# A change to a kernel

A Trainium2 kernel in raw Bass. Each change is traced through the code before it is run; then its result is given, and at the end why.

## The inputs

The reference program's inputs, by name, type and shape:

~~~text
x: float32 [32, 64, 1024]
cond_128: float32 [32, 128]
L0_cond_W0: float32 [128, 128]
L0_cond_b0: float32 [128]
L0_cond_W1: float32 [128, 128]
L0_cond_b1: float32 [128]
L0_cond_W2: float32 [128, 8]
L0_cond_b2: float32 [8]
L0_cond_weight: float32 [8, 64, 64, 1]
L0_cond_bias_k: float32 [8, 64]
L0_ffn_W_base: float32 [1024, 1024]
L0_ffn_gate_W: float32 [8, 1024]
L0_ffn_A: float32 [8, 8, 1024]
L0_ffn_B: float32 [8, 1024, 8]
~~~

## The kernel

This version passes the check below. Parts that the changes do not touch are left out, as marked.

~~~python
import concourse.bass as bass
from concourse import mybir
from contextlib import ExitStack
F32 = mybir.dt.float32
F32R = mybir.dt.float32r
U32 = mybir.dt.uint32
I32 = mybir.dt.int32
ACT = mybir.ActivationFunctionType
ALU = mybir.AluOpType
AX = mybir.AxisListType
P = 128
BATCH, CH, D = 32, 64, 1024
TOK = BATCH * CH
TILES = TOK // P
PAIRS = TILES // 2
KC = D // P
K = 8
E, R = 8, 8
ER = E * R
SCALING = 2.0
HID = 128
GZ = E + ER
OG = P // K // 2
NG = CH // OG
REP = P // K
AGG_BANK = 2
GS = 160
NAT = 4
G = 3
WIDTH = [364, 366, 366]
FIRST = [0, 364, 730]
NCOL = GZ + D
assert sum(WIDTH) == NCOL
SKIP = [GZ, 0, 0]
OUT0 = [0, WIDTH[0] - GZ, WIDTH[0] - GZ + WIDTH[1]]
OUTN = [WIDTH[0] - GZ, WIDTH[1], WIDTH[2]]
C_EMB, C_W0, C_W1, C_W2 = 0, 32, 160, 288
C_B0, C_B1, C_B2 = 296, 297, 298
C_MLP = 306
C_BK = 306
C_WL = C_BK + P
C_ALL = C_WL + NG * P
PC = 2
PIECES = G * KC // PC
PER_G = KC // PC
def build(nc, x, xt, wext, wn, bt, small, out):
    x_t = x.rearrange("b c h -> (b c) h").rearrange("(t p) h -> t p h", p=P)
    out_t = out.rearrange("b c h -> (b c) h").rearrange("(t p) h -> t p h", p=P)
    with ExitStack() as ctx:
        def sb(name, shape, dt=F32):
            return ctx.enter_context(nc.sbuf_tensor(name, shape, dt))
        def ps(name):
            return ctx.enter_context(nc.psum_tensor(name, [P, 512], F32))
        def sem(name):
            return ctx.enter_context(nc.semaphore(name))
# ... lines 56 to 62 left out
        w_sum = sb("w_sum", [P, NCOL])
        b_hi = sb("b_hi", [P, D], F32R)
        b_lo = sb("b_lo", [P, D], F32R)
        xt_raw = sb("xt_raw", [P, 2, D])
        xt_hi = sb("xt_hi", [P, 2, D], F32R)
        xt_lo = sb("xt_lo", [P, 2, D], F32R)
        x_nat = sb("x_nat", [P, 2, D])
# ... lines 70 to 75 left out
        bias = sb("bias", [P, TILES])
# ... lines 77 to 90 left out
        ident = sb("ident", [P, P])
# ... lines 92 to 101 left out
        weight = sb("weight", [P, 2])
        gate_a = sb("gate_a", [P, E])
        gate = sb("gate", [P, E])
        lora = sb("lora", [P, ER])
        lora_split = sb("lora_split", [P, 2, ER], F32R)
        lora_t = sb("lora_t", [P, P], F32R)
        z_ps = [ps(f"z_ps{g}") for g in range(G)]
        o_ps = [ps(f"o_ps{g}") for g in range(G)]
        t_ps = ps("t_ps")
        s_ps = ps("s_ps")
        mlp_loaded = sem("mlp_loaded")
        par_loaded = sem("par_loaded")
        bt_loaded = sem("bt_loaded")
# ... lines 115 to 117 left out
        xn_loaded = [sem("xn_loaded_even"), sem("xn_loaded_odd")]
        w_loaded = [sem(f"w_loaded{n}") for n in range(PIECES)]
        out_stored = [sem("out_stored_even"), sem("out_stored_odd")]
        consts = sem("consts")
# ... lines 122 to 124 left out
        expert_ready = sem("expert_ready")
# ... lines 126 to 137 left out
        w_hi_ready = sem("w_hi_ready")
        w_lo_ready = sem("w_lo_ready")
        g_part_ready = sem("g_part_ready")
        g_sum_mm = sem("g_sum_mm")
        g_sum_ready = sem("g_sum_ready")
        late_biased = sem("late_biased")
        wn_loaded = [sem(f"wn_loaded{n}") for n in range(NAT)]
        r_step = sem("r_step")
        diag_step = sem("diag_step")
        sum_mm = sem("sum_mm")
        sum_ready = sem("sum_ready")
        b_hi_ready = sem("b_hi_ready")
        b_lo_ready = sem("b_lo_ready")
        x_hi_ready = sem("x_hi_ready")
        x_lo_ready = sem("x_lo_ready")
        x0_hi_ready = sem("x0_hi_ready")
        x1_hi_ready = sem("x1_hi_ready")
        x01_lo_ready = sem("x01_lo_ready")
        x_biased = sem("x_biased")
        z_done = sem("z_done")
        z_hi_ready = sem("z_hi_ready")
        z_lo_ready = sem("z_lo_ready")
        blk_hi_ready = sem("blk_hi_ready")
        blk_lo_ready = sem("blk_lo_ready")
        o_done = sem("o_done")
        gate_step = sem("gate_step")
        ratio_ready = sem("ratio_ready")
        lora_t_mm = sem("lora_t_mm")
        lora_t_ready = sem("lora_t_ready")
        main_done = sem("main_done")
        evacuated = sem("evacuated")
        GATE_STEPS = 13
        Z_FIRST = [(0, 0), (1, 0), (0, 1), (0, 2), (1, 1), (1, 2)]
        agg_banks = [o_ps[1], o_ps[2], t_ps, z_ps[2]]
        def w_cols(w, g, k):
            at = KC * FIRST[g] + k * WIDTH[g]
            return w[:, at:at + WIDTH[g]]
        def piece(w, n):
            g, q = n // PER_G, n % PER_G
            at = KC * FIRST[g] + q * PC * WIDTH[g]
            return w[:, at:at + PC * WIDTH[g]]
        def x_half(half):
            return slice(half * D // 2, (half + 1) * D // 2)
        def z_at(t, g):
            return o_ps[0] if isinstance(t, int) and (t, g) == (0, 0) else z_ps[g]
        def z_place(t, g):
            if isinstance(t, int) and (t, g) in Z_FIRST:
                return Z_FIRST.index((t, g)) + 1
            return G * t + g + 1
        def z_cols(z, g):
            return z[:, FIRST[g]:FIRST[g] + WIDTH[g]]
        block = ctx.enter_context(nc.Block())
        @block.sync
        def _(sp):
            def load_xt(t, parity):
                sp.dma_start(xt_raw[:, parity, :], xt[t]).then_inc(xt_loaded[parity], 16)
            def load_xn(t, parity):
                sp.dma_start(x_nat[:, parity, :], x_t[t]).then_inc(xn_loaded[parity], 16)
            sp.dma_start(par[:, 0:C_MLP], small[:, 0:C_MLP]).then_inc(mlp_loaded, 16)
            def load_x01(t, half):
                cols = x_half(half)
                sp.dma_start(xt_raw[:, t, cols], xt[t][:, cols]).then_inc((x0_loaded, x1_loaded)[t][half], 16)
            def load_w(n):
                sp.dma_start(piece(w_raw, n), piece(wext, n)).then_inc(w_loaded[n], 16)
# ... lines 202 to 208 left out
            load_w(3)
            sp.dma_start(par[:, C_MLP:C_ALL], small[:, C_MLP:C_ALL]).then_inc(par_loaded, 16)
            for n in range(PER_G, PIECES):
                load_w(n)
            for half in range(2):
                sp.dma_start(out_sb[half * ER:(half + 1) * ER, 0, :], bt).then_inc(bt_loaded, 16)
            sp.wait_ge(x01_lo_ready, 3)
            load_xt(2, 0)
            load_xn(0, 0)
            load_xn(1, 1)
            def load_wn(n):
                sp.dma_start(w_nat[:, n % NAT, :], wn[n * P:(n + 1) * P, :]).then_inc(wn_loaded[n % NAT], 16)
            for n in range(NAT):
                load_wn(n)
            sp.wait_ge(x01_lo_ready, 4)
            load_xt(3, 1)
            for n in range(NAT, KC):
                sp.wait_ge(r_step, n - NAT + 1)
                load_wn(n)
            def step(j, parity, load_t=True, load=True, keep=False):
                t = 2 * j + parity
                if load_t:
                    sp.wait_ge(x_lo_ready, t - 2)
                    load_xt(t + 1, 1 - parity)
                sp.wait_ge(evacuated, G * t)
                if not keep:
                    sp.dma_start(out_t[t - 1], out_sb[:, 1 - parity, :]).then_inc(out_stored[1 - parity], 16)
                if load:
                    load_xn(t + 1, 1 - parity)
            step(0, 1, load_t=False, keep=True)
            step(1, 0, load_t=False, keep=True)
            sp.wait_ge(x_lo_ready, 1)
            load_xt(4, 0)
            for t in range(2):
# ... lines 243 to 257 left out
        def _(pool):
            nc.gpsimd.memset(ones[:, :], 1.0).then_inc(consts, 1)
            nc.gpsimd.memset(ones_r[:, :].bitcast(F32), 1.0).then_inc(ones_ready, 1)
            nc.gpsimd.memset(ident32[:, :], 0.0).then_inc(consts, 1)
            nc.gpsimd.memset(group_mask[:, :], 1.0).then_inc(consts, 1)
            nc.gpsimd.memset(ident[:, :], 0.0).then_inc(consts, 1)
            nc.gpsimd.memset(ones_32[:, :], 1.0).then_inc(ones32_ready, 1)
            nc.gpsimd.memset(blk_hi[:, :, :].bitcast(U32), 0).then_inc(zeros_ready, 1)
            nc.gpsimd.memset(blk_lo[:, :, :].bitcast(U32), 0).then_inc(zeros_ready, 1)
            pool.wait_ge(consts, 4)
            nc.gpsimd.affine_select(out=ident32[:, :], in_=ident32[:, :], compare_op=ALU.not_equal, fill=1.0,
                                    base=0, pattern=[[-1, BATCH]], channel_multiplier=1).then_inc(consts, 1)
            nc.gpsimd.affine_select(out=group_mask[:, :], in_=group_mask[:, :], compare_op=ALU.is_ge, fill=0.0,
                                    base=0, pattern=[[-K, REP]], channel_multiplier=1).then_inc(consts, 1)
            pool.wait_ge(consts, 6)
            nc.gpsimd.affine_select(out=group_mask[:, :], in_=group_mask[:, :], compare_op=ALU.is_ge, fill=0.0,
                                    base=K - 1, pattern=[[K, REP]], channel_multiplier=-1).then_inc(consts, 1)
            nc.gpsimd.affine_select(out=ident[:, :], in_=ident[:, :], compare_op=ALU.not_equal, fill=1.0,
                                    base=0, pattern=[[-1, P]], channel_multiplier=1).then_inc(consts, 1)
            nc.gpsimd.iota(expert_i[:, :], pattern=[[1, E]], base=0, channel_multiplier=0).then_inc(consts, 1)
            pool.wait_ge(consts, 9)
            nc.gpsimd.tensor_copy(expert_no[:, :], expert_i[:, :]).then_inc(expert_ready, 1)
            def x_low(t, parity):
                pool.wait_ge(x_hi_ready, t)
                nc.gpsimd.tensor_tensor(xt_lo[:, parity, :], xt_raw[:, parity, :],
                                        xt_hi[:, parity, :].bitcast(F32), ALU.subtract).then_inc(x_lo_ready, 1)
            def diagonal(n):
                pool.wait_ge(r_step, n + 1)
                nc.gpsimd.tensor_scalar(r_diag[:, n, :], ident[:, :], r_col[:, n:n + 1], None,
                                        ALU.mult).then_inc(diag_step, 1)
            pool.wait_ge(consts, 8)
            for n in range(4):
                diagonal(n)
            x_low(2, 0)
            for n in range(4, KC):
                diagonal(n)
            x_low(3, 1)
            with pool.Fori(2, PAIRS) as j:
                x_low(2 * j, 0)
                x_low(2 * j + 1, 1)
        @block.scalar
        def _(act):
            def x1_high(half):
                cols = x_half(half)
                act.wait_ge(x1_loaded[half], 16)
                nc.scalar.activation(xt_hi[:, 1, cols], xt_raw[:, 1, cols],
                                     ACT.Copy).then_inc((x1_hi_ready, x_hi_ready)[half], 1)
            def x_high(j, parity, first=False):
                t = 2 * j + parity
                act.wait_ge(xt_loaded[parity], j * 16)
                act.wait_ge(z_done, z_place(0, G - 1) if first else G * (t - 1))
                nc.scalar.activation(xt_hi[:, parity, :], xt_raw[:, parity, :], ACT.Copy).then_inc(x_hi_ready, 1)
            def w_high(n):
                act.wait_ge(w_loaded[n], 16)
                nc.scalar.activation(piece(w_hi, n), piece(w_raw, n), ACT.Copy).then_inc(w_hi_ready, 1)
            def z_high(t, g, first=False):
                act.wait_ge(z_done, z_place(t, g))
                if not first:
                    act.wait_ge(o_done, G * (t - 1) + g + 1)
                nc.scalar.activation(z_cols(z_hi, g), z_at(t, g)[:, 0:WIDTH[g]], ACT.Copy).then_inc(z_hi_ready, 1)
            def block_high(t, parity, first=False):
                if not first:
                    act.wait_ge(o_done, G * (t - 1))
                for s in range(2):
                    rows = slice(CH * s, CH * (s + 1))
                    nc.scalar.activation(blk_hi[rows, parity, rows],
                                         agg[rows, bass.ds(t, 1), :].rearrange("p t c -> p (t c)"),
                                         ACT.Copy).then_inc(blk_hi_ready, 1)
            def row_sum(n):
                act.wait_ge(wn_loaded[n % NAT], 16 * (n // NAT + 1))
                nc.scalar.activation(w_nat[:, n % NAT, :], w_nat[:, n % NAT, :], ACT.Copy,
                                     accum_out=r_col[:, n:n + 1]).then_inc(r_step, 1)
            def sum_copy(h):
                act.wait_ge(sum_mm, h + 1)
                cols = x_half(h)
                nc.scalar.activation(w_sum[:, GZ + cols.start:GZ + cols.stop], s_ps[:, :],
                                     ACT.Copy).then_inc(sum_ready, 1)
            def step(j, parity, last=False, sums=False):
                t = 2 * j + parity
                z_high(t - 1, 2)
                act.wait_ge(lora_t_mm, t)
                nc.scalar.activation(lora_t[:, :], t_ps[:, 0:P], ACT.Copy).then_inc(lora_t_ready, 1)
                if sums:
                    sum_copy(0)
                if not last:
                    x_high(j + parity, 1 - parity)
                z_high(t, 0)
                block_high(t, parity)
                if last:
                    ratio_exp(t)
                    z_high(t, 1)
                else:
                    z_high(t, 1)
                    ratio_exp(t)
            def ratio_exp(t):
                act.wait_ge(gate_step, GATE_STEPS * t + 3)
                nc.scalar.activation(ratio[:, 0:1], top[:, 0:1], ACT.Exp, bias=top[:, 1:2],
                                     scale=-1.0).then_inc(ratio_ready, 1)
# ... lines 356 to 372 left out
            for g in range(NG // AGG_BANK):
                act.wait_ge(agg_mm, g + 1)
                n = AGG_BANK * OG
                src = agg_banks[g][:, 0:n * TILES].rearrange("p (o t) -> p t o", o=n)
                nc.scalar.activation(agg[:, :, n * g:n * (g + 1)], src, ACT.Copy).then_inc(agg_ready, 1)
            act.wait_ge(zeros_ready, 2)
            act.wait_ge(agg_ready, NG // AGG_BANK)
            block_high(0, 0, first=True)
            for n in range(2 * PER_G + 1, PIECES):
                w_high(n)
            z_high(0, 1, first=True)
            act.wait_ge(g_sum_mm, 1)
            nc.scalar.activation(w_sum[:, 0:GZ], s_ps[:, GS:GS + GZ], ACT.Copy).then_inc(g_sum_ready, 1)
            act.wait_ge(consts, 8)
            nc.scalar.activation(ident_r[:, :], ident[:, :], ACT.Copy).then_inc(ident_ready, 1)
            ratio_exp(0)
            act.wait_ge(bt_loaded, 32)
            nc.scalar.activation(b_hi[:, :], out_sb[:, 0, :], ACT.Copy).then_inc(b_hi_ready, 1)
            z_high(0, 2, first=True)
            x_high(1, 0, first=True)
            z_high(1, 0)
            row_sum(0)
            act.wait_ge(lora_t_mm, 1)
            nc.scalar.activation(lora_t[:, :], t_ps[:, 0:P], ACT.Copy).then_inc(lora_t_ready, 1)
            block_high(1, 1, first=True)
            row_sum(1)
            z_high(1, 1)
            row_sum(2)
            row_sum(3)
            ratio_exp(1)
# ... lines 403 to 408 left out
            step(1, 1)
            with act.Fori(2, PAIRS - 1) as j:
                step(j, 0)
                step(j, 1)
            step(PAIRS - 1, 0)
            step(PAIRS - 1, 1, last=True)
            act.wait_ge(lora_t_mm, TILES)
            nc.scalar.activation(lora_t[:, :], t_ps[:, 0:P], ACT.Copy).then_inc(lora_t_ready, 1)
            z_high(TILES - 1, 2)
        @block.vector
        def _(dve):
            def x_low(t, half):
                cols = x_half(half)
                nc.vector.tensor_tensor(xt_lo[:, t, cols], xt_raw[:, t, cols],
                                        xt_hi[:, t, cols].bitcast(F32), ALU.subtract).then_inc(x01_lo_ready, 1)
            def w_low(n):
                dve.wait_ge(w0_hi_ready if n == 0 else w_hi_ready, max(n, 1))
                nc.vector.tensor_tensor(piece(w_lo, n), piece(w_raw, n), piece(w_hi, n).bitcast(F32),
                                        ALU.subtract).then_inc(w_lo_ready, 1)
            def z_low(t, g):
                dve.wait_ge(z_hi_ready, G * t + g + 1)
                nc.vector.tensor_tensor(z_cols(z_lo, g), z_at(t, g)[:, 0:WIDTH[g]], z_cols(z_hi, g).bitcast(F32),
                                        ALU.subtract).then_inc(z_lo_ready, 1)
            def block_low(t, parity):
                dve.wait_ge(blk_hi_ready, 2 * t + 2)
                for s in range(2):
                    rows = slice(CH * s, CH * (s + 1))
                    nc.vector.tensor_tensor(blk_lo[rows, parity, rows],
                                            agg[rows, bass.ds(t, 1), :].rearrange("p t c -> p (t c)"),
                                            blk_hi[rows, parity, rows].bitcast(F32),
                                            ALU.subtract).then_inc(blk_lo_ready, 1)
            def x_bias(j, parity, cols=slice(0, D)):
                t = 2 * j + parity
                dve.wait_ge(xn_loaded[parity], (j + 1) * 16)
                nc.vector.scalar_tensor_tensor(x_nat[:, parity, cols], w_sum[:, GZ + cols.start:GZ + cols.stop],
                                               bias[:, bass.ds(t, 1)], x_nat[:, parity, cols],
                                               ALU.mult, ALU.add).then_inc(x_biased, 1)
            def gating(t):
                base = GATE_STEPS * t
                dve.wait_ge(o_done, G * t + 1)
                nc.vector.scalar_tensor_tensor(logits[:, :], w_sum[:, 0:E], bias[:, bass.ds(t, 1)],
                                               o_ps[0][:, 0:E], ALU.mult, ALU.add).then_inc(gate_step, 1)
                dve.wait_ge(gate_step, base + 1)
                nc.vector.scalar_tensor_tensor(z_a[:, :], w_sum[:, E:GZ], bias[:, bass.ds(t, 1)],
                                               o_ps[0][:, E:GZ], ALU.mult, ALU.add).then_inc(gate_step, 1)
                nc.vector.max(top[:, :], logits[:, :]).then_inc(gate_step, 1)
                dve.wait_ge(ratio_ready, t + 1)
                nc.vector.tensor_scalar(denom[:, :], ratio[:, :], 1.0, 1.0 / SCALING,
                                        ALU.add, ALU.mult).then_inc(gate_step, 1)
                nc.vector.max_index(top_at[:, :], top[:, :], logits[:, :]).then_inc(gate_step, 1)
                dve.wait_ge(gate_step, base + 4)
                nc.vector.reciprocal(weight[:, 0:1], denom[:, :]).then_inc(gate_step, 1)
                dve.wait_ge(gate_step, base + 5)
                nc.vector.tensor_tensor(onehot[:, :, :], expert_no[:, None, :].to_broadcast([P, 2, E]),
                                        top_at[:, 0:2, None].to_broadcast([P, 2, E]),
                                        ALU.is_equal).then_inc(gate_step, 1)
                dve.wait_ge(gate_step, base + 6)
                nc.vector.tensor_tensor(weight[:, 1:2], weight[:, 0:1], ratio[:, :],
                                        ALU.mult).then_inc(gate_step, 1)
                dve.wait_ge(gate_step, base + 7)
                nc.vector.tensor_scalar(gate_a[:, :], onehot[:, 0, :], weight[:, 0:1], None,
                                        ALU.mult).then_inc(gate_step, 1)
                dve.wait_ge(gate_step, base + 9)
                nc.vector.scalar_tensor_tensor(gate[:, :], onehot[:, 1, :], weight[:, 1:2], gate_a[:, :],
                                               ALU.mult, ALU.add).then_inc(gate_step, 1)
                dve.wait_ge(gate_step, base + 10)
                nc.vector.tensor_tensor(lora[:, :].rearrange("p (e r) -> p e r", r=R),
                                        z_a[:, :].rearrange("p (e r) -> p e r", r=R),
                                        gate[:, :, None].to_broadcast([P, E, R]),
                                        ALU.mult).then_inc(gate_step, 1)
                dve.wait_ge(gate_step, base + 11)
                nc.vector.tensor_copy(lora_split[:, 0, :], lora[:, :]).then_inc(gate_step, 1)
                dve.wait_ge(gate_step, base + 12)
                nc.vector.tensor_tensor(lora_split[:, 1, :], lora[:, :], lora_split[:, 0, :].bitcast(F32),
                                        ALU.subtract).then_inc(gate_step, 1)
            def add_out(j, parity, first=False, groups=range(G), early=False):
                t = 2 * j + parity
                if early:
                    dve.wait_ge(xn_loaded[parity], 16)
                else:
                    dve.wait_ge(x_biased, t - 1)
                if not first:
                    dve.wait_ge(out_stored[parity], j * 16)
                for g in groups:
                    cols = slice(OUT0[g], OUT0[g] + OUTN[g])
                    dve.wait_ge(main_done, G * t + g + 1)
                    nc.vector.tensor_tensor(out_sb[:, parity, cols], o_ps[g][:, SKIP[g]:SKIP[g] + OUTN[g]],
                                            x_nat[:, parity, cols], ALU.add).then_inc(evacuated, 1)
            def late_bias(t):
                nc.vector.scalar_tensor_tensor(out_sb[:, t, :], w_sum[:, GZ:NCOL], bias[:, t:t + 1], out_sb[:, t, :],
                                               ALU.mult, ALU.add).then_inc(late_biased, 1)
            def step(j, parity, early=False, last=False):
                t = 2 * j + parity
                z_low(t - 1, 2)
                if not early:
                    x_bias(j, parity)
                z_low(t, 0)
                block_low(t, parity)
                add_out(j - 1 + parity, 1 - parity, first=early, early=early)
                if early:
                    z_low(t, 1)
                    gating(t)
                    dve.wait_ge(sum_ready, 2)
                    late_bias(0)
                    dve.wait_ge(evacuated, 2 * G)
                    late_bias(1)
                    x_bias(j, parity)
                elif last:
                    gating(t)
                    z_low(t, 1)
                else:
                    z_low(t, 1)
                    gating(t)
            def x0_high(half):
                cols = x_half(half)
                dve.wait_ge(x0_loaded[half], 16)
                nc.vector.tensor_copy(xt_hi[:, 0, cols], xt_raw[:, 0, cols]).then_inc(x0_hi_ready, 1)
                dve.wait_ge(x0_hi_ready, half + 1)
            x0_high(0)
            x_low(0, 0)
# ... lines 529 to 552 left out
            for s in range(2):
                rows = slice(CH * s, CH * (s + 1))
                att_s = att_t[rows, :].rearrange("p (t s) -> p t s", s=2)[:, :, s]
                nc.vector.tensor_tensor(att_diag[rows, :, :],
                                        group_mask[rows, OG * s:OG * (s + 1), None].to_broadcast([CH, OG, TILES]),
                                        att_s[:, None, :].to_broadcast([CH, OG, TILES]),
                                        ALU.mult).then_inc(diag_ready, 1)
            nc.vector.tensor_reduce(g_part[:, :],
                                    w_raw[:, 0:KC * WIDTH[0]].rearrange("p (k c) -> p c k", k=KC)[:, 0:GZ, :],
                                    AX.X, ALU.add).then_inc(g_part_ready, 1)
            for n in range(PER_G, 2 * PER_G):
                w_low(n)
            dve.wait_ge(bias_mm, 1)
            for s in range(2):
                rows = slice(CH * s, CH * (s + 1))
                src = s_ps[rows, 128:128 + BATCH].rearrange("p (t s) -> p t s", s=2)[:, :, s]
                nc.vector.tensor_copy(bias[rows, :], src).then_inc(bias_ready, 1)
            z_low(0, 0)
            w_low(2 * PER_G)
            block_low(0, 0)
            for n in range(2 * PER_G + 1, PIECES):
                w_low(n)
            z_low(0, 1)
            dve.wait_ge(expert_ready, 1)
            dve.wait_ge(bias_ready, 2)
            dve.wait_ge(g_sum_ready, 1)
            gating(0)
            dve.wait_ge(b_hi_ready, 1)
            nc.vector.tensor_tensor(b_lo[:, :], out_sb[:, 0, :], b_hi[:, :].bitcast(F32),
                                    ALU.subtract).then_inc(b_lo_ready, 1)
            def first_tile_out(g):
                cols = slice(OUT0[g], OUT0[g] + OUTN[g])
                dve.wait_ge(main_done, g + 1)
                nc.vector.tensor_tensor(out_sb[:, 0, cols], o_ps[g][:, SKIP[g]:SKIP[g] + OUTN[g]],
                                        x_nat[:, 0, cols], ALU.add).then_inc(evacuated, 1)
            z_low(0, 2)
            z_low(1, 0)
            block_low(1, 1)
            dve.wait_ge(xn_loaded[0], 16)
            first_tile_out(0)
            first_tile_out(1)
            z_low(1, 1)
            gating(1)
            first_tile_out(2)
            step(1, 0, early=True)
            step(1, 1)
            with dve.Fori(2, PAIRS - 1) as j:
                step(j, 0)
                step(j, 1)
            step(PAIRS - 1, 0)
            step(PAIRS - 1, 1, last=True)
            add_out(PAIRS - 1, 1, groups=range(1))
            z_low(TILES - 1, G - 1)
            add_out(PAIRS - 1, 1, groups=range(1, G - 1))
            cols = slice(OUT0[G - 1], D)
            dve.wait_ge(o_done, G * TILES)
            nc.vector.tensor_tensor(out_sb[:, 1, cols], o_ps[G - 1][:, 0:WIDTH[G - 1]], x_nat[:, 1, cols],
                                    ALU.add).then_inc(evacuated, 1)
        @block.tensor
        def _(pe):
            def z_group(t, parity, g, chunks=range(KC), by_piece=False, bank_free=False):
                if not bank_free:
                    pe.wait_ge(z_lo_ready, G * (t - 1) + g + 1)
                for k in chunks:
                    if by_piece and k % PC == 0:
                        pe.wait_ge(w_lo_ready, PER_G * g + k // PC + 1)
                    hi = xt_hi[:, parity, k * P:(k + 1) * P]
                    lo = xt_lo[:, parity, k * P:(k + 1) * P]
                    dst = z_at(t, g)[:, 0:WIDTH[g]]
                    nc.tensor.matmul(dst, hi, w_cols(w_hi, g, k), start=(k == 0), stop=False)
                    nc.tensor.matmul(dst, hi, w_cols(w_lo, g, k), start=False, stop=False)
                    last = nc.tensor.matmul(dst, lo, w_cols(w_hi, g, k), start=False, stop=(k == KC - 1))
                if k == KC - 1:
                    last.then_inc(z_done, 1)
            def o_group(t, parity, g, bank_free=False, start=True):
                pe.wait_ge(z_hi_ready, G * t + g + 1)
                if g == 0:
                    pe.wait_ge(blk_lo_ready, 2 * (t + 1))
                if not bank_free:
                    pe.wait_ge(evacuated, G * (t - 1) + g + 1)
                dst = o_ps[g][:, 0:WIDTH[g]]
                nc.tensor.matmul(dst, blk_hi[:, parity, :], z_cols(z_hi, g), start=start, stop=False,
                                 skip_group_check=True)
                nc.tensor.matmul(dst, blk_lo[:, parity, :], z_cols(z_hi, g), start=False, stop=False,
                                 skip_group_check=True)
                pe.wait_ge(z_lo_ready, G * t + g + 1)
                nc.tensor.matmul(dst, blk_hi[:, parity, :], z_cols(z_lo, g), start=False, stop=not start,
                                 skip_group_check=True).then_inc(o_done, 1)
            def lora_groups(t, groups=range(G)):
                pe.wait_ge(lora_t_ready, t + 1)
                for g in groups:
                    cols = slice(OUT0[g], OUT0[g] + OUTN[g])
                    dst = o_ps[g][:, SKIP[g]:SKIP[g] + OUTN[g]]
                    nc.tensor.matmul(dst, lora_t[:, :], b_hi[:, cols], start=False, stop=False,
                                     skip_group_check=True)
                    nc.tensor.matmul(dst, lora_t[:, :], b_lo[:, cols], start=False, stop=True,
                                     skip_group_check=True).then_inc(main_done, 1)
            def transpose_lora(t):
                pe.wait_ge(gate_step, GATE_STEPS * (t + 1))
                nc.tensor.matmul(t_ps[:, 0:P], lora_split[:, :, :].rearrange("p a c -> p (a c)"), ident_r[:, :],
                                 start=True, stop=True).then_inc(lora_t_mm, 1)
            def row_sums(h):
                if h > 0:
                    pe.wait_ge(sum_ready, h)
                pe.wait_ge(diag_step, 4 * (h + 1))
                nc.tensor.matmul(s_ps[:, :], ones_32[:, :],
                                 r_diag[:, 4 * h:4 * (h + 1), :].rearrange("p n c -> p (n c)"),
                                 start=True, stop=True).then_inc(sum_mm, 1)
            def step(j, parity, sums=False):
                t = 2 * j + parity
                pe.wait_ge(x_lo_ready, t - 1)
                if sums:
                    z_group(t, parity, 0, chunks=range(PC))
                    transpose_lora(t - 1)
                    z_group(t, parity, 0, chunks=range(PC, KC), bank_free=True)
                else:
                    z_group(t, parity, 0)
                o_group(t - 1, 1 - parity, 2)
                lora_groups(t - 1)
                z_group(t, parity, 1)
                o_group(t, parity, 0)
                z_group(t, parity, 2)
                if sums:
                    row_sums(1)
                o_group(t, parity, 1)
                transpose_lora(t)
            def warm(n):
                for _ in range(n):
                    nc.tensor.matmul(t_ps[:, :], ones_r[:, :], ones_r[:, None, :].to_broadcast([P, 4, P]),
                                     start=True, stop=True)
# ... lines 683 to 699 left out
            def first_z(t, q):
                pe.wait_ge(x01_lo_ready, 1 + t + 2 * (q // 2))
                z_group(t, t, 0, chunks=range(PC * q, PC * (q + 1)), by_piece=True, bank_free=True)
# ... lines 703 to 723 left out
                                      att_diag[:, :, :].rearrange("p o t -> p (o t)"), start=True, stop=True)
                if g % AGG_BANK == AGG_BANK - 1:
                    mm.then_inc(agg_mm, 1)
            z_group(0, 0, 1, by_piece=True, bank_free=True)
            pe.wait_ge(bias_ready, 2)
            pe.wait_ge(ones32_ready, 1)
            pe.wait_ge(g_part_ready, 1)
            nc.tensor.matmul(s_ps[:, GS:GS + GZ], ones_32[:, :], g_part[:, :], start=True, stop=True).then_inc(g_sum_mm, 1)
            pe.wait_ge(agg_ready, NG // AGG_BANK)
            pe.wait_ge(z_lo_ready, 1)
            o_group(0, 0, 0, bank_free=True)
            z_group(0, 0, 2, by_piece=True, bank_free=True)
            o_group(0, 0, 1, bank_free=True)
            z_group(1, 1, 1, chunks=range(KC - 2))
            pe.wait_ge(ident_ready, 1)
            transpose_lora(0)
            z_group(1, 1, 1, chunks=range(KC - 2, KC), bank_free=True)
            o_group(0, 0, 2, bank_free=True)
            pe.wait_ge(b_lo_ready, 1)
            lora_groups(0)
            z_group(1, 1, 2, chunks=range(PC))
            o_group(1, 1, 0)
            z_group(1, 1, 2, chunks=range(PC, KC), bank_free=True)
            o_group(1, 1, 1)
            pe.wait_ge(g_sum_ready, 1)
            row_sums(0)
            step(1, 0, sums=True)
            step(1, 1)
            with pe.Fori(2, PAIRS - 1) as j:
                step(j, 0)
                step(j, 1)
            step(PAIRS - 1, 0)
            t = TILES - 1
            pe.wait_ge(x_lo_ready, t - 1)
            z_group(t, 1, 0)
            o_group(t - 1, 0, 2)
# ... lines 760 to 764 left out
            o_group(t, 1, 1)
            transpose_lora(t)
            z_group(t, 1, 2, chunks=range(KC // 2, KC), bank_free=True)
            lora_groups(t, groups=range(G - 1))
            pe.wait_ge(evacuated, G * t)
            dst = o_ps[G - 1][:, 0:WIDTH[G - 1]]
            nc.tensor.matmul(dst, lora_t[:, :], b_hi[:, OUT0[G - 1]:D], start=True, stop=False,
                             skip_group_check=True)
            nc.tensor.matmul(dst, lora_t[:, :], b_lo[:, OUT0[G - 1]:D], start=False, stop=False,
                             skip_group_check=True)
            o_group(t, 1, G - 1, start=False)
def kernel(**inputs):
    import numpy as np
    import concourse.bacc as bacc
    from concourse import mybir as mb
    from concourse.bass_utils import run_bass_kernel_spmd
    a = {k: np.asarray(v) for k, v in inputs.items()}
    wt = np.concatenate([a["L0_ffn_gate_W"], a["L0_ffn_A"].reshape(ER, D), a["L0_ffn_W_base"]], axis=0).T
    wt = wt.reshape(KC, P, NCOL).transpose(1, 0, 2)
    wext = np.concatenate([wt[:, :, f:f + n].reshape(P, KC * n) for f, n in zip(FIRST, WIDTH)], axis=1)
    bt = a["L0_ffn_B"].transpose(0, 2, 1).reshape(ER, D)
    small = np.zeros((P, C_ALL), np.float32)
    small[:, C_EMB:C_EMB + BATCH] = a["cond_128"].T
    small[:, C_W0:C_W0 + HID] = a["L0_cond_W0"]
    small[:, C_W1:C_W1 + HID] = a["L0_cond_W1"]
    small[:, C_W2:C_W2 + K] = a["L0_cond_W2"]
    small[:, C_B0] = a["L0_cond_b0"]
    small[:, C_B1] = a["L0_cond_b1"]
    small[0, C_B2:C_B2 + K] = a["L0_cond_b2"]
    for s in range(2):
        small[0:K, C_BK + CH * s:C_BK + CH * (s + 1)] = a["L0_cond_bias_k"]
    wl = a["L0_cond_weight"].reshape(K, NG, OG, CH).transpose(2, 0, 1, 3).reshape(CH, NG, CH)
    for s in range(2):
        view = small[CH * s:CH * (s + 1), C_WL:C_ALL]
        for g in range(NG):
            view[:, P * g + CH * s:P * g + CH * (s + 1)] = wl[:, g]
    xt = a["x"].reshape(TILES, P, KC, P).transpose(0, 3, 2, 1).reshape(TILES, P, D)
    nc = bacc.Bacc("TRN2", target_bir_lowering=False, num_devices=1)
    arrays = {"x_in": a["x"], "xt_in": xt, "wext_in": wext, "wn_in": a["L0_ffn_W_base"], "bt_in": bt, "small_in": small}
    arrays = {k: np.ascontiguousarray(v) for k, v in arrays.items()}
    aps = [nc.dram_tensor(k, v.shape, mb.dt.from_np(v.dtype), kind="ExternalInput").ap() for k, v in arrays.items()]
    out = nc.dram_tensor("out_0", (BATCH, CH, D), mb.dt.float32, kind="ExternalOutput").ap()
    build(nc, *aps, out)
    r = run_bass_kernel_spmd(nc, [arrays], core_ids=[0])
    return r.results[0]["out_0"]
~~~

## The check

Each version is built for the chip and then run in the instruction-level simulator with its race detector on. The run must end, and the outputs must be finite and agree with the reference within bounds. A version can fail by a data race, a semaphore race, a deadlock, NaN or inf, wrong values, a read of memory that it has not written, or a refusal by the build. The simulator fills memory that was never written with NaN and refuses most reads of bytes that still belong to an earlier tile.

## Change 1, to the kernel above

~~~diff
--- before.py
+++ after.py
@@ -25,7 +25,9 @@
 REP = P // K
 AGG_BANK = 2
 GS = 160
-NAT = 4
+TS = 256
+ROW_HI, ROW_LO = 64, 96
+NAT = 3
 G = 3
 WIDTH = [364, 366, 366]
 FIRST = [0, 364, 730]
@@ -105,6 +107,10 @@
         lora = sb("lora", [P, ER])
         lora_split = sb("lora_split", [P, 2, ER], F32R)
         lora_t = sb("lora_t", [P, P], F32R)
+        lora_b = sb("lora_b", [P, P], F32R)
+        bias_row = sb("bias_row", [P, TILES, P])
+        bias_t_hi = sb("bias_t_hi", [TILES, P], F32R)
+        bias_t_lo = sb("bias_t_lo", [TILES, P], F32R)
         z_ps = [ps(f"z_ps{g}") for g in range(G)]
         o_ps = [ps(f"o_ps{g}") for g in range(G)]
         t_ps = ps("t_ps")
@@ -141,6 +147,13 @@
         g_sum_mm = sem("g_sum_mm")
         g_sum_ready = sem("g_sum_ready")
         late_biased = sem("late_biased")
+        bias_t_mm = sem("bias_t_mm")
+        bias_t_hi_ready = sem("bias_t_hi_ready")
+        bias_t_lo_ready = sem("bias_t_lo_ready")
+        row_zeroed = sem("row_zeroed")
+        row_loaded = sem("row_loaded")
+        row_hi_ready = sem("row_hi_ready")
+        row_lo_ready = sem("row_lo_ready")
         wn_loaded = [sem(f"wn_loaded{n}") for n in range(NAT)]
         r_step = sem("r_step")
         diag_step = sem("diag_step")
@@ -153,7 +166,6 @@
         x0_hi_ready = sem("x0_hi_ready")
         x1_hi_ready = sem("x1_hi_ready")
         x01_lo_ready = sem("x01_lo_ready")
-        x_biased = sem("x_biased")
         z_done = sem("z_done")
         z_hi_ready = sem("z_hi_ready")
         z_lo_ready = sem("z_lo_ready")
@@ -222,6 +234,14 @@
                 load_wn(n)
             sp.wait_ge(x01_lo_ready, 4)
             load_xt(3, 1)
+            sp.wait_ge(row_zeroed, 1)
+            sp.wait_ge(bias_t_hi_ready, 1)
+            for row in (ROW_HI, ROW_LO):
+                sp.dma_start(bias_row[row:row + 1, :, :],
+                             bias_t_hi[:, :].bitcast(F32)).then_inc(row_loaded, 16)
+            sp.wait_ge(bias_t_lo_ready, 1)
+            sp.dma_start(bias_row[ROW_HI + 1:ROW_HI + 2, :, :],
+                         bias_t_lo[:, :].bitcast(F32)).then_inc(row_loaded, 16)
             for n in range(NAT, KC):
                 sp.wait_ge(r_step, n - NAT + 1)
                 load_wn(n)
@@ -277,24 +297,16 @@
             nc.gpsimd.iota(expert_i[:, :], pattern=[[1, E]], base=0, channel_multiplier=0).then_inc(consts, 1)
             pool.wait_ge(consts, 9)
             nc.gpsimd.tensor_copy(expert_no[:, :], expert_i[:, :]).then_inc(expert_ready, 1)
-            def x_low(t, parity):
-                pool.wait_ge(x_hi_ready, t)
-                nc.gpsimd.tensor_tensor(xt_lo[:, parity, :], xt_raw[:, parity, :],
-                                        xt_hi[:, parity, :].bitcast(F32), ALU.subtract).then_inc(x_lo_ready, 1)
             def diagonal(n):
                 pool.wait_ge(r_step, n + 1)
                 nc.gpsimd.tensor_scalar(r_diag[:, n, :], ident[:, :], r_col[:, n:n + 1], None,
                                         ALU.mult).then_inc(diag_step, 1)
             pool.wait_ge(consts, 8)
-            for n in range(4):
+            pool.wait_ge(expert_ready, 1)
+            nc.gpsimd.memset(bias_row[ROW_HI:P, :, :], 0.0).then_inc(row_zeroed, 1)
+            pool.wait_ge(row_zeroed, 1)
+            for n in range(KC):
                 diagonal(n)
-            x_low(2, 0)
-            for n in range(4, KC):
-                diagonal(n)
-            x_low(3, 1)
-            with pool.Fori(2, PAIRS) as j:
-                x_low(2 * j, 0)
-                x_low(2 * j + 1, 1)
         @block.scalar
         def _(act):
             def x1_high(half):
@@ -329,14 +341,27 @@
                                      accum_out=r_col[:, n:n + 1]).then_inc(r_step, 1)
             def sum_copy(h):
                 act.wait_ge(sum_mm, h + 1)
+                act.wait_ge(b_lo_ready, 1)
                 cols = x_half(h)
+                nc.scalar.activation(b_lo[ROW_LO:ROW_LO + 1, cols], s_ps[ROW_LO:ROW_LO + 1, :],
+                                     ACT.Copy).then_inc(row_hi_ready, 1)
+                nc.scalar.activation(b_lo[ROW_HI:ROW_HI + 2, cols], s_ps[ROW_HI:ROW_HI + 2, :],
+                                     ACT.Copy).then_inc(row_hi_ready, 1)
                 nc.scalar.activation(w_sum[:, GZ + cols.start:GZ + cols.stop], s_ps[:, :],
                                      ACT.Copy).then_inc(sum_ready, 1)
+            def lora_copy(t, biased=True):
+                act.wait_ge(lora_t_mm, t + 1)
+                nc.scalar.activation(lora_t[:, :], t_ps[:, 0:P], ACT.Copy).then_inc(lora_t_ready, 1)
+                nc.scalar.activation(lora_b[0:ER, :], t_ps[0:ER, 0:P], ACT.Copy).then_inc(lora_t_ready, 1)
+                if biased:
+                    act.wait_ge(row_loaded, 48)
+                    nc.scalar.activation(lora_b[ROW_HI:P, :],
+                                         bias_row[ROW_HI:P, bass.ds(t, 1), :].rearrange("p t c -> p (t c)"),
+                                         ACT.Copy).then_inc(lora_t_ready, 1)
             def step(j, parity, last=False, sums=False):
                 t = 2 * j + parity
                 z_high(t - 1, 2)
-                act.wait_ge(lora_t_mm, t)
-                nc.scalar.activation(lora_t[:, :], t_ps[:, 0:P], ACT.Copy).then_inc(lora_t_ready, 1)
+                lora_copy(t - 1, biased=not sums)
                 if sums:
                     sum_copy(0)
                 if not last:
@@ -382,6 +407,8 @@
                 w_high(n)
             z_high(0, 1, first=True)
             act.wait_ge(g_sum_mm, 1)
+            act.wait_ge(bias_t_mm, 1)
+            nc.scalar.activation(bias_t_hi[:, :], s_ps[0:TILES, TS:TS + P], ACT.Copy).then_inc(bias_t_hi_ready, 1)
             nc.scalar.activation(w_sum[:, 0:GZ], s_ps[:, GS:GS + GZ], ACT.Copy).then_inc(g_sum_ready, 1)
             act.wait_ge(consts, 8)
             nc.scalar.activation(ident_r[:, :], ident[:, :], ACT.Copy).then_inc(ident_ready, 1)
@@ -392,8 +419,7 @@
             x_high(1, 0, first=True)
             z_high(1, 0)
             row_sum(0)
-            act.wait_ge(lora_t_mm, 1)
-            nc.scalar.activation(lora_t[:, :], t_ps[:, 0:P], ACT.Copy).then_inc(lora_t_ready, 1)
+            lora_copy(0, biased=False)
             block_high(1, 1, first=True)
             row_sum(1)
             z_high(1, 1)
@@ -412,8 +438,7 @@
                 step(j, 1)
             step(PAIRS - 1, 0)
             step(PAIRS - 1, 1, last=True)
-            act.wait_ge(lora_t_mm, TILES)
-            nc.scalar.activation(lora_t[:, :], t_ps[:, 0:P], ACT.Copy).then_inc(lora_t_ready, 1)
+            lora_copy(TILES - 1)
             z_high(TILES - 1, 2)
         @block.vector
         def _(dve):
@@ -437,12 +462,16 @@
                                             agg[rows, bass.ds(t, 1), :].rearrange("p t c -> p (t c)"),
                                             blk_hi[rows, parity, rows].bitcast(F32),
                                             ALU.subtract).then_inc(blk_lo_ready, 1)
-            def x_bias(j, parity, cols=slice(0, D)):
-                t = 2 * j + parity
-                dve.wait_ge(xn_loaded[parity], (j + 1) * 16)
-                nc.vector.scalar_tensor_tensor(x_nat[:, parity, cols], w_sum[:, GZ + cols.start:GZ + cols.stop],
-                                               bias[:, bass.ds(t, 1)], x_nat[:, parity, cols],
-                                               ALU.mult, ALU.add).then_inc(x_biased, 1)
+            def x_low_next(t, parity):
+                dve.wait_ge(x_hi_ready, t)
+                nc.vector.tensor_tensor(xt_lo[:, parity, :], xt_raw[:, parity, :],
+                                        xt_hi[:, parity, :].bitcast(F32), ALU.subtract).then_inc(x_lo_ready, 1)
+            def row_low(h):
+                cols = x_half(h)
+                dve.wait_ge(row_hi_ready, 2 * h + 1)
+                nc.vector.tensor_tensor(b_lo[ROW_LO:ROW_LO + 1, cols], s_ps[ROW_LO:ROW_LO + 1, :],
+                                        b_lo[ROW_LO:ROW_LO + 1, cols].bitcast(F32),
+                                        ALU.subtract).then_inc(row_lo_ready, 1)
             def gating(t):
                 base = GATE_STEPS * t
                 dve.wait_ge(o_done, G * t + 1)
@@ -481,12 +510,9 @@
                 dve.wait_ge(gate_step, base + 12)
                 nc.vector.tensor_tensor(lora_split[:, 1, :], lora[:, :], lora_split[:, 0, :].bitcast(F32),
                                         ALU.subtract).then_inc(gate_step, 1)
-            def add_out(j, parity, first=False, groups=range(G), early=False):
+            def add_out(j, parity, first=False, groups=range(G)):
                 t = 2 * j + parity
-                if early:
-                    dve.wait_ge(xn_loaded[parity], 16)
-                else:
-                    dve.wait_ge(x_biased, t - 1)
+                dve.wait_ge(xn_loaded[parity], (j + 1) * 16)
                 if not first:
                     dve.wait_ge(out_stored[parity], j * 16)
                 for g in groups:
@@ -497,28 +523,28 @@
             def late_bias(t):
                 nc.vector.scalar_tensor_tensor(out_sb[:, t, :], w_sum[:, GZ:NCOL], bias[:, t:t + 1], out_sb[:, t, :],
                                                ALU.mult, ALU.add).then_inc(late_biased, 1)
-            def step(j, parity, early=False, last=False):
+            def step(j, parity, early=False, late=False, last=False):
                 t = 2 * j + parity
                 z_low(t - 1, 2)
-                if not early:
-                    x_bias(j, parity)
-                z_low(t, 0)
-                block_low(t, parity)
-                add_out(j - 1 + parity, 1 - parity, first=early, early=early)
-                if early:
-                    z_low(t, 1)
-                    gating(t)
+                if late:
+                    row_low(1)
                     dve.wait_ge(sum_ready, 2)
                     late_bias(0)
                     dve.wait_ge(evacuated, 2 * G)
                     late_bias(1)
-                    x_bias(j, parity)
-                elif last:
+                if not last:
+                    x_low_next(t + 1, 1 - parity)
+                z_low(t, 0)
+                block_low(t, parity)
+                add_out(j - 1 + parity, 1 - parity, first=early)
+                if last:
                     gating(t)
                     z_low(t, 1)
                 else:
                     z_low(t, 1)
                     gating(t)
+                if early:
+                    row_low(0)
             def x0_high(half):
                 cols = x_half(half)
                 dve.wait_ge(x0_loaded[half], 16)
@@ -573,6 +599,9 @@
             for n in range(2 * PER_G + 1, PIECES):
                 w_low(n)
             z_low(0, 1)
+            dve.wait_ge(bias_t_hi_ready, 1)
+            nc.vector.tensor_tensor(bias_t_lo[:, :], s_ps[0:TILES, TS:TS + P], bias_t_hi[:, :].bitcast(F32),
+                                    ALU.subtract).then_inc(bias_t_lo_ready, 1)
             dve.wait_ge(expert_ready, 1)
             dve.wait_ge(bias_ready, 2)
             dve.wait_ge(g_sum_ready, 1)
@@ -588,6 +617,7 @@
             z_low(0, 2)
             z_low(1, 0)
             block_low(1, 1)
+            x_low_next(2, 0)
             dve.wait_ge(xn_loaded[0], 16)
             first_tile_out(0)
             first_tile_out(1)
@@ -595,7 +625,7 @@
             gating(1)
             first_tile_out(2)
             step(1, 0, early=True)
-            step(1, 1)
+            step(1, 1, late=True)
             with dve.Fori(2, PAIRS - 1) as j:
                 step(j, 0)
                 step(j, 1)
@@ -638,15 +668,17 @@
                 pe.wait_ge(z_lo_ready, G * t + g + 1)
                 nc.tensor.matmul(dst, blk_hi[:, parity, :], z_cols(z_lo, g), start=False, stop=not start,
                                  skip_group_check=True).then_inc(o_done, 1)
-            def lora_groups(t, groups=range(G)):
-                pe.wait_ge(lora_t_ready, t + 1)
+            def lora_pair(dst, cols, biased, start=False):
+                rows = slice(0, P if biased else ER)
+                nc.tensor.matmul(dst, lora_t[:, :], b_hi[:, cols], start=start, stop=False, skip_group_check=True)
+                return nc.tensor.matmul(dst, lora_b[rows, :], b_lo[rows, cols], start=False, stop=not start,
+                                        skip_group_check=True)
+            def lora_groups(t, groups=range(G), copies=None):
+                pe.wait_ge(lora_t_ready, copies or 3 * t + 1)
                 for g in groups:
                     cols = slice(OUT0[g], OUT0[g] + OUTN[g])
                     dst = o_ps[g][:, SKIP[g]:SKIP[g] + OUTN[g]]
-                    nc.tensor.matmul(dst, lora_t[:, :], b_hi[:, cols], start=False, stop=False,
-                                     skip_group_check=True)
-                    nc.tensor.matmul(dst, lora_t[:, :], b_lo[:, cols], start=False, stop=True,
-                                     skip_group_check=True).then_inc(main_done, 1)
+                    lora_pair(dst, cols, copies is None).then_inc(main_done, 1)
             def transpose_lora(t):
                 pe.wait_ge(gate_step, GATE_STEPS * (t + 1))
                 nc.tensor.matmul(t_ps[:, 0:P], lora_split[:, :, :].rearrange("p a c -> p (a c)"), ident_r[:, :],
@@ -654,11 +686,12 @@
             def row_sums(h):
                 if h > 0:
                     pe.wait_ge(sum_ready, h)
+                    pe.wait_ge(row_lo_ready, h)
                 pe.wait_ge(diag_step, 4 * (h + 1))
                 nc.tensor.matmul(s_ps[:, :], ones_32[:, :],
                                  r_diag[:, 4 * h:4 * (h + 1), :].rearrange("p n c -> p (n c)"),
                                  start=True, stop=True).then_inc(sum_mm, 1)
-            def step(j, parity, sums=False):
+            def step(j, parity, sums=False, late=False):
                 t = 2 * j + parity
                 pe.wait_ge(x_lo_ready, t - 1)
                 if sums:
@@ -668,7 +701,10 @@
                 else:
                     z_group(t, parity, 0)
                 o_group(t - 1, 1 - parity, 2)
-                lora_groups(t - 1)
+                if late:
+                    pe.wait_ge(row_lo_ready, 2)
+                    pe.wait_ge(row_hi_ready, 4)
+                lora_groups(t - 1, copies=4 if sums else None)
                 z_group(t, parity, 1)
                 o_group(t, parity, 0)
                 z_group(t, parity, 2)
@@ -727,6 +763,8 @@
             z_group(0, 0, 1, by_piece=True, bank_free=True)
             pe.wait_ge(bias_ready, 2)
             pe.wait_ge(ones32_ready, 1)
+            pe.wait_ge(consts, 8)
+            nc.tensor.matmul(s_ps[0:TILES, TS:TS + P], bias[:, :], ident[:, :], start=True, stop=True).then_inc(bias_t_mm, 1)
             pe.wait_ge(g_part_ready, 1)
             nc.tensor.matmul(s_ps[:, GS:GS + GZ], ones_32[:, :], g_part[:, :], start=True, stop=True).then_inc(g_sum_mm, 1)
             pe.wait_ge(agg_ready, NG // AGG_BANK)
@@ -740,15 +778,16 @@
             z_group(1, 1, 1, chunks=range(KC - 2, KC), bank_free=True)
             o_group(0, 0, 2, bank_free=True)
             pe.wait_ge(b_lo_ready, 1)
-            lora_groups(0)
+            lora_groups(0, copies=2)
             z_group(1, 1, 2, chunks=range(PC))
             o_group(1, 1, 0)
             z_group(1, 1, 2, chunks=range(PC, KC), bank_free=True)
             o_group(1, 1, 1)
             pe.wait_ge(g_sum_ready, 1)
+            pe.wait_ge(bias_t_lo_ready, 1)
             row_sums(0)
             step(1, 0, sums=True)
-            step(1, 1)
+            step(1, 1, late=True)
             with pe.Fori(2, PAIRS - 1) as j:
                 step(j, 0)
                 step(j, 1)
@@ -768,10 +807,7 @@
             lora_groups(t, groups=range(G - 1))
             pe.wait_ge(evacuated, G * t)
             dst = o_ps[G - 1][:, 0:WIDTH[G - 1]]
-            nc.tensor.matmul(dst, lora_t[:, :], b_hi[:, OUT0[G - 1]:D], start=True, stop=False,
-                             skip_group_check=True)
-            nc.tensor.matmul(dst, lora_t[:, :], b_lo[:, OUT0[G - 1]:D], start=False, stop=False,
-                             skip_group_check=True)
+            lora_pair(dst, slice(OUT0[G - 1], D), True, start=True)
             o_group(t, 1, G - 1, start=False)
 def kernel(**inputs):
     import numpy as np
~~~

### Trace

1. Hunks in order.
- `TS = 256`, `ROW_HI, ROW_LO = 64, 96`, `NAT` 4 to 3.
- New SBUF tensors `lora_b`, `bias_row` [128,16,128], `bias_t_hi`, `bias_t_lo` [16,128]; seven new semaphores; `x_biased` removed.
- SP: three SBUF-to-SBUF DMAs into `bias_row` rows 64, 96, 65, counting `row_loaded` to 48.
- Pool: `x_low` removed; memset of `bias_row[64:128]`; eight `diagonal` calls in a row.
- ACT `sum_copy`: two copies from `s_ps` into `b_lo` rows 96 and 64:66 (`row_hi_ready`). `lora_copy`: two or three copies (`lora_t_ready`).
- ACT prologue: `bias_t_hi` copied from `s_ps[0:16, 256:384]`.
- DVE: `x_bias` removed; `x_low_next`, `row_low` added; `add_out` waits on `xn_loaded`; `step` reordered; `bias_t_lo` subtract from `s_ps`.
- PE: `lora_pair`, new `lora_t_ready` counts, waits on `row_lo_ready`, `row_hi_ready`, `bias_t_lo_ready`; a transposing matmul of `bias` into `s_ps`.

2. Space. `bias_row` adds 8192 bytes per partition and the three small tensors add 512 each, 9728 in total. If `w_nat` is sized by `NAT`, it loses 4096. Most allocations are left out, so no total can be formed.

3. The rule for `s_ps`. It is a [128,512] fp32 tensor, one bank. The Trainium skill, page "PSUM — Partial Sum Buffer", states that two engines on the same bank and 32-partition quadrant at once collide, reads against reads included, even at disjoint columns. Each new `s_ps` access is tested against that.

4. Prologue, PE writes. The `bias_t_mm` matmul follows `pe.wait_ge(bias_ready, 2)`, so the DVE copies out of `s_ps[rows, 128:160]` are complete. The `g_sum_mm` matmul comes next. ACT waits for `g_sum_mm` 1 before its new read, so that read lies after both writes. The second `start=True` clears bits only, so columns 256:384 keep their data.

5. Prologue, ACT against DVE. ACT issues two reads in order:
- `bias_t_hi[:, :] <- s_ps[0:TILES, TS:TS + P]`, incrementing `bias_t_hi_ready`;
- `w_sum[:, 0:GZ] <- s_ps[:, GS:GS + GZ]`, partitions 0 to 127, columns 160:232, incrementing `g_sum_ready`.

DVE runs `dve.wait_ge(bias_t_hi_ready, 1)` and then reads `s_ps[0:16, 256:384]` for `bias_t_lo`. Is that read ordered against the second ACT read? `dve.wait_ge(g_sum_ready, 1)` stands after the subtract, not before it. The earlier DVE wait is `z_low(0, 1)`, `z_hi_ready >= 2`, met by `z_high(0, 1, first=True)`, which ACT issues before both copies. ACT has no wait on `bias_t_lo_ready` between its two reads. DVE is therefore released at the moment the first copy ends, with the second copy next in the ACT queue. Both touch quadrant 0 of the same bank with nothing ordering them: a bank conflict between ACT and DVE.

6. The first `row_sums`. `row_sums(0)` overwrites all of `s_ps` after `g_sum_ready` 1 and `bias_t_lo_ready` 1. `g_sum_ready` comes from the second ACT read, and both readers are finished by then. That write is covered.

7. `sum_copy(0)` against `row_low(0)`. ACT reads `s_ps` row 96 (`row_hi_ready` 1), rows 64:66 (2), then the whole bank (`sum_ready` 1). `row_low(0)` waits only for `row_hi_ready >= 1` and reads row 96, quadrant 3, which the third ACT read also covers. Is there an indirect order? `row_low(0)` ends DVE `step(1, 0)`, after `z_low(2, 0)` waited for `z_hi_ready >= 7`. That comes from `z_high(2, 0)`, issued on ACT after `sum_copy(0)`, so ACT's FIFO has moved past the whole-bank read. This pair is plausibly ordered through that chain.

8. `sum_copy(1)` against `row_low(1)`. The call site of `sum_copy(1)` is in the lines left out (403 to 408). In DVE `step(1, 1, late=True)`, `row_low(1)` waits for `row_hi_ready >= 3`, and `dve.wait_ge(sum_ready, 2)` comes after it. The preceding `z_low(2, 2)` waits for `z_high(2, 2)` in ACT `step(1, 1)`, after line 408, which would order the pair if `sum_copy(1)` lies in those lines. The printed code does not settle it.

9. `lora_t_ready` counts. Tile 0 gives 2 (`copies=2`). Tile 1 runs `biased=not sums`, giving 4 (`copies=4`), provided the ACT call left out passes `sums=True`. Tile 2 gives 7 = 3·2+1, tile 8 gives 25, tile 15 gives 46. All increments come from ACT and the numbers agree. `row_loaded` is waited only at its full 48.

10. Overwrites of `lora_b`. `lora_copy(t)` waits for `lora_t_mm >= t+1`. PE issues `transpose_lora(t)` after `lora_groups(t-1)`, and the skill's page "TensorE: Matmul & The Clock Gate" says matmuls end in program order. One trip differs: with `sums`, `transpose_lora(1)` runs in `step(1, 0)`, still after `lora_groups(0)`. The old readers are done.

11. Rows of `b_lo`. ACT writes rows 64, 65 and 96 after `b_lo_ready` 1. Tiles 0 and 1 read `b_lo[0:64]` only. Tile 2 reads all rows after `row_lo_ready` 2 and `row_hi_ready` 4. `lora_b` rows 66:96 and 97:128 are zeros from the memset, against finite `b_lo` rows. Rows 64, 65, 96 give bias_hi·sum_hi + bias_lo·sum_hi + bias_hi·sum_lo. `lora_b[0:64]` is the transposed high half of `lora`, so only the low×low product is dropped.

12. `x_lo_ready` on DVE. `x_low_next(2, 0)` gives 1, `step(1, 0)` gives 2 for tile 3, and so on to 14 for tile 15, matching `pe.wait_ge(x_lo_ready, t - 1)`. The overwrite of `xt_lo` follows `x_hi_ready`, itself behind `z_done`, as it did on Pool. `add_out` for tile t waits for `xn_loaded` (j+1)·16, one load per tile of that parity, and the reload stays behind `evacuated`.

13. Deadlock with `NAT = 3`. `row_sum(3)` needs `wn_loaded[0] >= 32`. SP issues `load_wn(3)` after `r_step` 1 and after `bias_t_lo_ready`, which DVE raises before `gating(0)`, with no dependence on `row_sum`. `row_zeroed` comes from Pool before any `diagonal`. The printed waits form no cycle. The calls `row_sum(4..7)` are left out.

14. Legality. New engine operands start at partitions 0, 64 or 96. `row_low` has one PSUM input and one SBUF input. The DMA from 16 partitions into one partition of shape [1,16,128] has equal element counts; the Trainium skill does not say whether the builder accepts unequal shapes. A refusal here or for space is possible but is not shown by the printed lines.

15. Weighing. The conflict of step 5 is shown fully by printed lines, has no ordering edge on any schedule, and comes in the prologue, before every other suspicion. A build refusal (steps 2 and 14) would come earlier but is only possible. The forecast is a data race: the ACT read into `w_sum[:, 0:GZ]` and the DVE read for `bias_t_lo`, both in quadrant 0 of the `s_ps` bank.

Verdict before the run: it fails with a data race (chance of passing: 17 in 100).

### Result

The version failed with a data race.

~~~text
PsumBankConflict: PSUM bank conflict (core 0): DVE READ(s_ps) and the earlier Activation READ(s_ps) both use PSUM bank 7, partitions 0-31, and nothing orders them: the earlier instruction is Activation instruction #26 and engine DVE is only synchronized with Activation instructions through #25.
Prior Instruction I-271 : ACT Activation out=[dt.float32@w_sum_set:[[1096, 128], [1, 72]]] in=[dt.float32@s_ps_set+160:[[512, 128], [1, 72]], 0, 1, 0] func=ActivationFunctionType.Copy  update:S[g_sum_ready]++1
Current Instruction I-622 : DVE TensorTensor wait:S[bias_t_hi_ready]>=1 out=[dt.float32r@bias_t_lo_set:[[128, 16], [1, 128]]] in=[dt.float32@s_ps_set+256:[[512, 16], [1, 128]], dt.float32@bias_t_hi_set:[[128, 16], [1, 128]]] op=AluOpType.subtract  update:S[bias_t_lo_ready]++1
~~~

## Trying a fix

Step 5 found it: I-622, the `bias_t_lo` subtract, waits only on `bias_t_hi_ready`, so DVE knows ACT through #25, while I-271, #26, reads quadrant 0 of bank 7. The subtract must follow `g_sum_ready`. `row_low` likewise should wait for the last `sum_copy` read.

~~~diff
--- before.py
+++ after.py
@@ -470,4 +470,5 @@
                 cols = x_half(h)
                 dve.wait_ge(row_hi_ready, 2 * h + 1)
+                dve.wait_ge(sum_ready, h + 1)
                 nc.vector.tensor_tensor(b_lo[ROW_LO:ROW_LO + 1, cols], s_ps[ROW_LO:ROW_LO + 1, :],
                                         b_lo[ROW_LO:ROW_LO + 1, cols].bitcast(F32),
@@ -601,9 +602,9 @@
             z_low(0, 1)
             dve.wait_ge(bias_t_hi_ready, 1)
+            dve.wait_ge(g_sum_ready, 1)
             nc.vector.tensor_tensor(bias_t_lo[:, :], s_ps[0:TILES, TS:TS + P], bias_t_hi[:, :].bitcast(F32),
                                     ALU.subtract).then_inc(bias_t_lo_ready, 1)
             dve.wait_ge(expert_ready, 1)
             dve.wait_ge(bias_ready, 2)
-            dve.wait_ge(g_sum_ready, 1)
             gating(0)
             dve.wait_ge(b_hi_ready, 1)
~~~

`g_sum_ready` 1 marks the end of ACT's second `s_ps` read, and `sum_ready` `h + 1` the end of each `sum_copy`. Neither increment depends on the DVE subtract held behind it, so the printed waits form no new cycle. No count or space total changes. The remaining risk is a second fault hidden behind the first, likely around the calls left out; the counts in steps 9 and 12 make a pass more likely. Chance of passing: 83 in 100.

The patched version passed the check.

The pass confirms that ordering the subtract behind I-271 cures the reported conflict; on a chip the patched version was not run. It gives up the overlap of those two reads. Moving the `g_sum_ready` wait, not adding one, still keeps `gating(0)` behind it. The `row_low` wait was not tested alone: whether the pair needed it is not proven, since the ACT calls that run `sum_copy(0)` and `sum_copy(1)` are in lines left out, and it leaves `dve.wait_ge(sum_ready, 2)` in `step` redundant.

## Why change 1 failed

The deciding rule comes from the Trainium skill, page "PSUM — Partial Sum Buffer": two engines on one bank and quadrant at once collide, reads included, at any columns. Before the change, the DVE copies into `bias` ended first, through `bias_ready` 2 and `g_sum_mm` 1. On a chip, harm needs an actual overlap: the page reports `PSUM_COLLISION`, status 1004, and mostly wrong data for colliding readers.

The trace in hindsight. Step 5 decided it and named the exact pair of reads. The counts of step 9 (2, 4, 7, 25, 46) and step 12 (14 for tile 15) recount correctly, step 9 with its proviso about the left-out call. The failing run already settled steps 2 and 14: that version built and reached the simulator, so neither space nor the DMA shapes were refused. The patched version ran to its end, so the cycle that step 13 looked for did not arise there. Steps 7 and 8 concern `row_low`; since the patch adds a wait there, the pass does not tell whether that pair was ordered in the failing version.

To carry over. When a change adds a read or a write of a PSUM bank, check its order against every access that another engine makes to that bank and quadrant, not only the instruction that produced its operand. A copy queued just behind the signalling one is not ordered by that signal, and other columns do not make it safe.
